# A change to a kernel

A Trainium2 kernel in raw Bass for eight cores. Each change is traced through the code before it is run; then its result is given, and at the end why.

## The inputs

From the reference program:

~~~python
kernel_name = 'mk_adaln_d1_jaxref_2048_dc5f6f'
~~~

The reference program's inputs, by name, type and shape, before any split over the cores:

~~~text
L0_attn_x: float32 [1, 8192, 2048]
L0_attn_Wq: float32 [2048, 2048]
L0_attn_Wk: float32 [2048, 2048]
L0_attn_Wv: float32 [2048, 2048]
L0_attn_Wo: float32 [2048, 2048]
L0_attn_bo: float32 [2048]
L0_attn_lq1: float32 [64]
L0_attn_lq2: float32 [64]
L0_attn_lk1: float32 [64]
L0_attn_lk2: float32 [64]
L0_ffn_w_gate: float32 [8192, 2048]
L0_ffn_w_up: float32 [8192, 2048]
L0_ffn_w_down: float32 [2048, 8192]
L0_c: float32 [1, 2048]
L0_wmod: float32 [2048, 12288]
~~~

## The kernel

This version passes the check below. Parts that the changes do not touch are left out, as marked.

~~~python
import numpy as np
import concourse.bass as bass
import concourse.mybir as mybir
from concourse.bass_utils import run_bass_kernel_spmd
F32 = mybir.dt.float32
BF16 = mybir.dt.bfloat16
I16 = mybir.dt.int16
FP8 = mybir.dt.float8e4
ALU = mybir.AluOpType
AF = mybir.ActivationFunctionType
AX = mybir.AxisListType
NCORE = 8
DIM = 2048
TOKC = 1024
NH = 16
D = 64
TWOH = 32
DI = 8192
LAM_INIT = 0.8 - 0.6 * float(np.exp(-0.3 * 12))
SCALE = D ** (-0.5)
EPS = 1e-5
QB = 128.0
C_FW = float(np.float32(1.0 / np.sqrt(DI)))
def _perm_qk():
    p = np.zeros(DIM, dtype=np.int64)
    for i in range(TWOH):
        pp, h = i // 16, i % 16
        for d in range(D):
            p[i * D + d] = h * 128 + 2 * d + pp
    return p
def _hadamard(n):
    h = np.array([[1.0]], dtype=np.float32)
    while h.shape[0] < n:
        h = np.block([[h, h], [h, -h]])
    return np.ascontiguousarray(h.astype(np.float32))
def build_program():
    nc = bass.Bass("TRN2", target_bir_lowering=False)
    def din(name, shape, dt=F32):
        return nc.dram_tensor(name, list(shape), dt, kind="ExternalInput").ap()
# ... lines 40 to 46 left out
    y = nc.dram_tensor("y", [DIM, TOKC], F32, kind="ExternalOutput").ap()
    x2scr = nc.dram_tensor("x2scr", [DIM, TOKC], F32, kind="Internal").ap()
    qscr = nc.dram_tensor("qscr", [DIM, TOKC], F32, kind="Internal").ap()
    kscr = nc.dram_tensor("kscr", [DIM, TOKC], F32, kind="Internal").ap()
    vscr = nc.dram_tensor("vscr", [TOKC, DIM], F32, kind="Internal").ap()
    tD = nc.dram_tensor("tD", [16 * 128, 8192], FP8, kind="Internal").ap()
    uscr = nc.dram_tensor("uscr", [4 * 128, 16384], F32, kind="Internal").ap()
    def sball(name, shape, dt=F32):
        return nc.sbuf_tensor(name, list(shape), dt).__enter__()
    AR = sball("AR", [128, 51968])
    CST = sball("CST", [128, 552])
# ... lines 58 to 70 left out
    PS = nc.psum_tensor("PS", [128, 4096], F32).__enter__()
    pbk = [PS[:, i * 512:(i + 1) * 512] for i in range(8)]
    def sem(name):
        return nc.semaphore(name).__enter__()
    KB = 256
    def arena(kb, cols):
        return AR[:, int(kb * KB):int(kb * KB) + cols]
    HHI = arena(0, 8192).bitcast(BF16)
    HLO = arena(32, 8192).bitcast(BF16)
    X = arena(64, 16384)
    NRING = 4
    def ring(n):
        return arena(128 + 8 * (n % NRING), 2048)
    def wbase(w):
        return 168 + 8 * (w % 4) if w < 48 else (112, 120, 96, 104)[w % 4]
    def whi(w):
        return arena(wbase(w), 1024).bitcast(BF16)
    def wlo(w):
        return arena(wbase(w) + 4, 1024).bitcast(BF16)
    PACC = arena(168, 2048)
    CROW = arena(176, 2048)[0:1, :]
    PROWA = arena(184, 1024)
    PROWB = arena(188, 1024)
    PSQ = [arena(192, 1024), arena(196, 1024)]
    GACC = [arena(64, 2048), arena(72, 2048), arena(80, 2048), arena(88, 2048)]
    def qkev(s):
        return arena(96 + 4 * (s % 3), 1024)
    Q2 = arena(64, 4096)
    K2 = arena(80, 4096)
    def vev(b):
        return arena(96 + 2 * (b % 3), 512)
    def ebuf(j):
        return arena(102 + 2 * (j % 4), 512)
    SHB = arena(110, 256)
    DBUF = arena(111, 256)
    DT = arena(112, 4096)
    AHI = arena(0, 8192).bitcast(BF16)
    ALO = arena(32, 8192).bitcast(BF16)
    def bdg(gr):
        return arena(64 + 8 * (gr % 2), 2048)
    def vgr(gr):
        return arena(80 + 8 * (gr % 2), 2048)
    def outs(j):
        return arena(102 + 2 * (j % 4), 512)
    def sqj(j):
        return arena(96 + 2 * (j % 3), 512)
    X2H = [arena(64, 8192), arena(168, 8192)]
    SACC = arena(160, 1024)
    QACC = arena(164, 1024)
    WSQ = arena(200, 512)
    BGATE = lamt[:, 32:48]
    WOU = [(fo, h) for fo in range(14) for h in range(2)]
    WOU += [(14, 0), (15, 0), (14, 1), (15, 1)]
    def x2c(fo, h):
        return X2H[h][:, fo * 512:(fo + 1) * 512]
    ROWA = [arena(112, 512), arena(16, 512)]
    ROWB = [arena(114, 512), arena(18, 512)]
    FTM = [arena(116, 512), arena(20, 512)]
    FACC = [arena(118, 1024), arena(22, 1024)]
    FDG = [arena(122, 512), arena(26, 512)]
    FM = [arena(124, 512), arena(28, 512)]
    SBC = [arena(126, 512), arena(200, 512)]
# ... lines 133 to 189 left out
    GVEC = [1, 0, 2, 3, 4, 5]
    ring_order = [("G", i) for i in range(32)] + [("W", 0), ("W", 1)]
    nm, ng = 0, 32
    WO_M = [3] * 12 + [2] * 2 + [0, 0]
    QK_T = [4] * 16 + [5] * 16
    QK_G = [3] * 8 + [2] * 20 + [0] * 4
# ... lines 196 to 209 left out
    for fo in range(16):
# ... lines 211 to 216 left out
    QK_SPILL = {pos[("W", s + 4)] + 1: s for s in range(30)}
    def ring_src(kind, i):
        if kind == "W":
            return wP[i * 128:(i + 1) * 128, :]
        if kind == "G":
            r = GVEC[i // 16] * 16 + i % 16
            return wmP[r * 128:(r + 1) * 128, :]
        src = (wgP, wuP, wdP)[i // 64]
        return src[(i % 64) * 128:(i % 64 + 1) * 128, :]
    def ring_wait(e, kind, i):
        n = pos[(kind, i)]
        e.wait_ge(ring_ld[n % NRING], 16 * (n // NRING + 1))
    def ring_slot(kind, i):
        return ring(pos[(kind, i)])
# ... lines 231 to 237 left out
        def qk_spill(s):
            dst = qscr if s < 16 else kscr
            fc = s % 16
            q.wait_ge(projev_done, 2 * s + 2)
            q.dma_start(out=dst[fc * 128:(fc + 1) * 128, :],
                        in_=qkev(s)).then_inc(qks_done[s % 3], 16)
        def v_spill(b):
            c, tp = b // 4, b % 4
            q.wait_ge(vev_done, b + 1)
            q.dma_start(
                out=vscr[tp * 256:(tp + 1) * 256, c * 256:(c + 1) * 256].rearrange(
                    "(b t) e -> t b e", t=128),
                in_=vev(b).rearrange("p (b e) -> p b e", b=2)).then_inc(vs_done[b % 3], 16)
        def qk_load(i):
            for j, (dst, src) in enumerate(((Q2, qscr), (K2, kscr))):
                for par in range(2):
                    t0 = i * 256 + par * 128
                    q.dma_start(
                        out=dst[64 * par:64 * par + 64, :].rearrange("p (i t) -> p i t", t=128),
                        in_=src.rearrange("(i d) t -> d i t", d=64)[:, :, t0:t0 + 128]
                    ).then_inc(qk_ld[2 * j + par], 16)
        def vg_load(gr):
            q.dma_start(
                out=vgr(gr).rearrange("p (g e) -> p g e", e=128),
                in_=vscr.rearrange("t (j e) -> (t j) e", e=128)[
                    gr * 2048:(gr + 1) * 2048, :].rearrange("(g p) e -> p g e", p=128)
            ).then_inc(vg_ld[gr % 2], 16)
        def xr_load(h, p):
            q.dma_start(
                out=X2H[h][:, p * 2048:(p + 1) * 2048].rearrange("p (c t) -> p c t", t=512),
                in_=xT[p * 512:(p + 1) * 512, h * 512:(h + 1) * 512].rearrange(
                    "(c p) t -> p c t", p=128)).then_inc(xr_ld[h][p], 16)
        def x2_spill(h, p, units):
            q.wait_ge(x2_done, units)
            q.dma_start(
                out=x2scr[p * 512:(p + 1) * 512, h * 512:(h + 1) * 512].rearrange(
                    "(c p) t -> p c t", p=128),
                in_=X2H[h][:, p * 2048:(p + 1) * 2048].rearrange("p (c t) -> p c t", t=512)
            ).then_inc(x2s_done[h][p], 16)
# ... lines 277 to 371 left out
        def mean(m):
            ring_wait(s_, "M", m)
            sl = ring_slot("M", m)
            s_.activation(sl, sl, AF.Abs, accum_out=redp[:, m:m + 1]).then_inc(mean_done, 1)
        def qk_evict(s, half):
            n = 2 * s + half
            s_.wait_ge(proj_done, n + 1)
            if s == 0:
                s_.wait_ge(hlo_done, 16)
            if half == 0 and s >= 3:
                s_.wait_ge(qks_done[s % 3], 16 * (s // 3))
            s_.activation(qkev(s)[:, half * 512:(half + 1) * 512], pbk[n % 4],
                          AF.Copy).then_inc(projev_done, 1)
        def v_evict(b):
            s_.wait_ge(v_done, b + 1)
            if b >= 3:
                s_.wait_ge(vs_done[b % 3], 16 * (b // 3))
            elif b == 0:
                for d in range(3):
                    s_.wait_ge(qks_done[d], 16 * (11 if d < 2 else 10))
            s_.activation(vev(b), pbk[b % 4], AF.Copy).then_inc(vev_done, 1)
        def sm_exp(i, hb):
            s_.wait_ge(smsub_done, 4 * i + 2 * hb + 2)
            for par in range(2):
                j = 4 * i + 2 * par + hb
                s_.activation(ebuf(j), ebuf(j), AF.Exp, scale=SCALE).then_inc(smexp_done, 1)
# ... lines 398 to 439 left out
        def a_hi(j):
            s_.wait_ge(tr_done, j + 1)
            s_.activation(
                AHI.rearrange("p (a t) -> p a t", t=1024)[:, :, j * 32:(j + 1) * 32],
                pbk[4 + j % 4].rearrange("p (t a) -> p a t", a=16),
                AF.Copy).then_inc(ahi_done, 1)
        def rms_root(j):
            rr = rmst[:, 80 + (j % 4) * 4:84 + (j % 4) * 4]
            s_.wait_ge(rms_rcp, j + 1)
            s_.activation(rr, rr, AF.Sqrt, scale=(1.0 - LAM_INIT) ** 2).then_inc(rms_sqrt, 1)
# ... lines 450 to 468 left out
        def x2_square(n):
            fo, h = WOU[n]
            s_.wait_ge(x2_done, n + 1)
            if n >= 1:
                s_.wait_ge(sacc_done, n)
            s_.activation(WSQ, x2c(fo, h), AF.Square).then_inc(x2sq_done, 1)
        s_.wait_ge(mv_ready, 6)
        for n, (fo, h) in enumerate(WOU):
# ... lines 477 to 486 left out
        def row_root(h):
            s_.wait_ge(ln_rcp, 2 + h)
            s_.activation(ROWA[h], ROWA[h], AF.Sqrt).then_inc(ln_sqrt, 1)
# ... lines 490 to 492 left out
    def at_pe(t):
        def stats_mm(ci):
            xc = X[:, ci * 1024:(ci + 1) * 1024]
            for half in range(2):
                t.matmul(pbk[half], ones128[:], xc[:, half * 512:(half + 1) * 512],
                         start=(ci == 0), stop=(ci == 15))
            t.wait_ge(sq_done, ci + 1)
            for half in range(2):
                mm = t.matmul(pbk[2 + half], ones128[:],
                              PSQ[ci % 2][:, half * 512:(half + 1) * 512],
                              start=(ci == 0), stop=(ci == 15))
            mm.then_inc(stat_mm, 1)
        def mv_sum(v, acc):
            t.wait_ge(gemv_done, 16 if v == 0 else 16 * v)
            if v >= 2:
                t.wait_ge(mv_ready, v - 1)
            else:
                t.wait_ge(stat_read, 1)
            bank = pbk[0] if v == 0 else pbk[6 + v % 2]
            for jb in range(16):
                mm = t.matmul(bank[:, jb:jb + 1], acc[:, jb * 128:(jb + 1) * 128],
                              ones128[:, 0:1], start=True, stop=True)
            mm.then_inc(mvsum_done, 1)
        def gemv_row(i):
            ci = i - 16
            ring_wait(t, "G", i)
            w = ring_slot("G", i)
            for nb in range(4):
                mm = t.matmul(pbk[4 + nb][0:1, :], cfm[:, ci:ci + 1],
                              w[:, nb * 512:(nb + 1) * 512], start=(ci == 0), stop=(ci == 15))
            mm.then_inc(gemvp_done, 1)
        def mv_turn():
            t.wait_ge(crow_a, 1)
            t.wait_ge(crow_v, 1)
            for jb in range(16):
                mm = t.matmul(pbk[1][:, jb:jb + 1], CROW[:, jb * 128:(jb + 1) * 128],
                              ones128[0:1, 0:1], start=True, stop=True)
            mm.then_inc(mvsum_done, 1)
# ... lines 531 to 568 left out
        SCORE_FIRST, SCORE_GROUP = 4, 24
# ... lines 570 to 616 left out
        def av(j):
# ... lines 618 to 625 left out
            for x in range(4):
                G = 4 * b + x
# ... lines 628 to 631 left out
        def tr(j):
            t.wait_ge(outs_done, j + 1)
            if j >= 4:
                t.wait_ge(ahi_done, j - 3)
                t.wait_ge(alo_done, j - 3)
            elif j == 0:
                t.wait_ge(smsub_done, 16)
            for x in range(4):
                mm = t.transpose(pbk[4 + j % 4][:, x * 128:(x + 1) * 128],
                                 outs(j)[:, x * 128:(x + 1) * 128], ident)
            mm.then_inc(tr_done, 1)
# ... lines 643 to 649 left out
        def ln2_sums(h):
            t.wait_ge(sacc_done, 30 + 2 * h)
            t.matmul(pbk[4 + 2 * h], ones128[:], SACC[:, h * 512:(h + 1) * 512],
                     start=True, stop=True)
            t.matmul(pbk[5 + 2 * h], ones128[:], QACC[:, h * 512:(h + 1) * 512],
                     start=True, stop=True).then_inc(ln2_mm, 1)
        def first_sums():
            ln2_sums(0)
            t.wait_ge(wm_red, 1)
            t.matmul(pbk[6][:, 0:3], ones128[:], redp[:, 192:195], start=True,
                     stop=True).then_inc(wm_mm, 1)
        for n, (fo, h) in enumerate(WOU):
# ... lines 662 to 672 left out
    def at_dve(v):
# ... lines 674 to 676 left out
        v.drain()
        v.tensor_reduce(lamt[:, 64:65], lamt[:, 0:64], axis=AX.X, op=ALU.add)
        v.drain()
        v.tensor_tensor(lamt[:, 0:64], lqk[:, 64:128], lqk[:, 192:256], op=ALU.mult)
        v.drain()
        v.tensor_reduce(lamt[:, 65:66], lamt[:, 0:64], axis=AX.X, op=ALU.add).then_inc(lam_sum, 1)
        v.wait_ge(lam_exp, 1)
        v.tensor_tensor(lamt[:, 68:69], lamt[:, 67:68], lamt[:, 66:67], op=ALU.subtract)
        v.drain()
        v.tensor_scalar(ppt[:, 0:1], lamt[:, 68:69], -LAM_INIT, None, op0=ALU.add)
        v.wait_ge(silu_c, 1)
        def gemv(i, acc):
            ci = i % 16
            ring_wait(v, "G", i)
            v.drain()
            w = ring_slot("G", i)
            if ci == 0:
                v.tensor_scalar(acc, w, cfm[:, 0:1], None, op0=ALU.mult).then_inc(gemv_done, 1)
            else:
                v.scalar_tensor_tensor(acc, w, cfm[:, ci:ci + 1], acc, op0=ALU.mult,
                                       op1=ALU.add).then_inc(gemv_done, 1)
        def mv_final(n):
            vec = GVEC[n]
# ... lines 700 to 702 left out
            if vec in (1, 4):
                v.tensor_scalar(mv, ps, 1.0, None, op0=ALU.add).then_inc(mv_ready, 1)
            elif vec in (0, 3):
                v.tensor_copy(mv, ps).then_inc(mv_ready, 1)
            else:
# ... lines 708 to 714 left out
                v.drain()
                v.scalar_tensor_tensor(mv, ga, -1.0, gb, op0=ALU.add,
                                       op1=ALU.mult).then_inc(mv_ready, 1)
                if vec == 2:
                    v.drain()
                    v.tensor_tensor(BGATE, mv, bofm, op=ALU.mult)
        def ln_rows(which, rowa, rowb, tm):
            v.tensor_scalar(tm, PS[:, 0:1024], 1.0 / DIM, None, op0=ALU.mult)
            st = v.tensor_scalar(rowa, PS[:, 1024:2048], 1.0 / DIM, EPS, op0=ALU.mult,
                                 op1=ALU.add)
            if which == 0:
                st.then_inc(stat_read, 1)
# ... lines 727 to 735 left out
        def xn(ci):
            xc = X[:, ci * 1024:(ci + 1) * 1024]
            v.tensor_tensor(xc, xc, PROWA, op=ALU.mult)
            v.drain()
            v.tensor_tensor(xc, xc, PROWB, op=ALU.add).then_inc(xn_done, 1)
        for i in range(16):
            gemv(i, PACC)
# ... lines 743 to 750 left out
        def w_lo(w):
            v.wait_ge(whi_done, w + 1)
            v.tensor_tensor(wlo(w), ring_slot("W", w), whi(w),
                            op=ALU.subtract).then_inc(wlo_done, 1)
# ... lines 755 to 757 left out
        for ci in range(16):
            v.wait_ge(hhi_done, ci + 1)
            v.scalar_tensor_tensor(HLO[:, ci * 1024:(ci + 1) * 1024],
                                   X[:, ci * 1024:(ci + 1) * 1024], mvec[:, ci:ci + 1],
                                   HHI[:, ci * 1024:(ci + 1) * 1024], op0=ALU.add,
                                   op1=ALU.subtract).then_inc(hlo_done, 1)
        w_lo(1)
# ... lines 765 to 772 left out
        def sm_front(j):
            i, par, hb = j // 4, (j // 2) % 2, j % 2
            bank = pbk[4 + 2 * par + hb]
            mx = rmst[:, 16 + (j % 4) * 16:32 + (j % 4) * 16]
            v.tensor_reduce(mx, bank.rearrange("p (g k) -> p g k", k=32), axis=AX.X, op=ALU.max)
            v.drain()
            v.tensor_tensor(ebuf(j).rearrange("p (g k) -> p g k", k=32),
                            bank.rearrange("p (g k) -> p g k", k=32),
                            mx.unsqueeze(2).broadcast_to((128, 16, 32)),
                            op=ALU.subtract).then_inc(smsub_done, 1)
        def sm_back(j):
            mx = rmst[:, 16 + (j % 4) * 16:32 + (j % 4) * 16]
            e3 = ebuf(j).rearrange("p (g k) -> p g k", k=32)
            v.wait_ge(smexp_done, 4 * (j // 4) + 2 * (j % 2) + (j // 2) % 2 + 1)
            v.tensor_reduce(mx, e3, axis=AX.X, op=ALU.add)
            v.drain()
            v.reciprocal(mx, mx)
# ... lines 790 to 795 left out
            v.scalar_tensor_tensor(DBUF.rearrange("p (g k) -> p g k", k=16),
                                   SHB.rearrange("p (g k) -> p g k", k=16), ppt[:, 0:1],
                                   e3[:, :, 0:16], op0=ALU.mult, op1=ALU.add)
            v.drain()
            v.transpose(DT[:, j * 256:(j + 1) * 256], DBUF).then_inc(dt_done, 1)
# ... lines 801 to 833 left out
        def a_lo(j):
            v.wait_ge(ahi_done, j + 1)
            v.tensor_tensor(
                ALO.rearrange("p (a t) -> p a t", t=1024)[:, :, j * 32:(j + 1) * 32],
                pbk[4 + j % 4].rearrange("p (t a) -> p a t", a=16),
                AHI.rearrange("p (a t) -> p a t", t=1024)[:, :, j * 32:(j + 1) * 32],
                op=ALU.subtract).then_inc(alo_done, 1)
        bd(0)
        bd(1)
        def rms_recip(j):
            ms = rmst[:, (j % 4) * 4:(j % 4) * 4 + 4]
            rr = rmst[:, 80 + (j % 4) * 4:84 + (j % 4) * 4]
            v.wait_ge(avsq_done, j + 1)
            v.tensor_scalar(rr, ms, 1.0 / 128.0, EPS, op0=ALU.mult, op1=ALU.add)
            v.drain()
            v.reciprocal(rr, rr).then_inc(rms_rcp, 1)
        def av_scale(j):
            rr = rmst[:, 80 + (j % 4) * 4:84 + (j % 4) * 4]
            v.wait_ge(rms_sqrt, j + 1)
            if j >= 4:
                v.wait_ge(tr_done, j - 3)
            v.tensor_tensor(outs(j).rearrange("p (g e) -> p g e", e=128),
                            pbk[j % 4].rearrange("p (g e) -> p g e", e=128),
                            rr.unsqueeze(2).broadcast_to((128, 4, 128)),
                            op=ALU.mult).then_inc(outs_done, 1)
# ... lines 859 to 871 left out
        def x2_evict(n):
# ... lines 873 to 877 left out
            v.scalar_tensor_tensor(x, pbk[n % 4], mvec[:, 32 + fo:33 + fo], x,
                                   op0=ALU.mult, op1=ALU.add).then_inc(x2_done, 1)
            v.drain()
            if fo == 0:
                v.tensor_copy(sa, x)
                v.wait_ge(x2sq_done, n + 1)
                v.tensor_copy(qa, WSQ).then_inc(sacc_done, 1)
            else:
                v.tensor_tensor(sa, sa, x, op=ALU.add)
                v.wait_ge(x2sq_done, n + 1)
                v.tensor_tensor(qa, qa, WSQ, op=ALU.add).then_inc(sacc_done, 1)
        for n, (fo, h) in enumerate(WOU[:30]):
            if h == 0 and fo < 14:
                w_lo(50 + fo)
            x2_evict(n)
            if n == 28:
                v.wait_ge(mean_done, 192)
                v.tensor_reduce(redp[:, 192:195],
                                redp[:, 0:192].rearrange("p (g k) -> p g k", k=64),
                                axis=AX.X, op=ALU.add).then_inc(wm_red, 1)
        v.wait_ge(wm_mm, 1)
        v.tensor_scalar(ppt[:, 1:4], pbk[6][:, 0:3], 1.0 / (DIM * DI), EPS, op0=ALU.mult,
                        op1=ALU.max)
        v.drain()
        v.reciprocal(ppt[:, 7:10], ppt[:, 1:4]).then_inc(wm_ready, 1)
        return x2_evict
    inv_dim = 1.0 / QB
    H2Q = [arena(0, 4096).bitcast(BF16), arena(16, 4096).bitcast(BF16)]
    TGU = arena(64, 4096).bitcast(BF16)
    TDN = arena(80, 2048).bitcast(FP8)
    RING = arena(104, 24576)
    GS = arena(96, 1024)
    SU = arena(100, 1024)
    def stage(t):
        return arena(32 + 8 * (t % 4), 2048)
    def stage16(t):
        return arena(32 + 8 * (t % 4), 1024).bitcast(I16)
    def tgu(k, which):
        if k < 4:
            return arena(128 + 8 * k + 4 * which, 1024).bitcast(BF16)
        s = (k % 2) * 2 + which
        return TGU[:, s * 2048:(s + 1) * 2048]
    def tdn(k):
        return TDN[:, (k % 4) * 2048:(k % 4) * 2048 + 2048]
    def gt(n):
        return arena(88 + 2 * (n % 2), 512)
    def vt(n):
        return arena(92 + 2 * (n % 2), 512)
    def slot(k, h):
        c = (k % 24) * 1024 + h * 512
        return RING[:, c:c + 512]
    gbank = [pbk[0], pbk[2]]
    ubank = [pbk[1], pbk[3]]
    NAHEAD = 6
    def hbank(n):
        return pbk[4 + n % 4] if n >= 2 * NAHEAD else pbk[6 + n % 2]
    def x16(h, c):
        return arena((64, 168)[h] + 8 * c, 1024).bitcast(I16)
    FCOL = colt[:, 0:4]
    UQ = arena(0, 16384)
    UQ5 = UQ.rearrange("p (a b c x) -> p a b c x", a=2, b=2, c=4)
    ZB = [arena(64, 8192).bitcast(BF16), arena(168, 8192).bitcast(BF16)]
    S16 = [arena(104, 2048).bitcast(I16), arena(112, 2048).bitcast(I16)]
    ABSB = arena(104, 4096)
    WDT = [arena(kb, 2048).bitcast(FP8) for kb in (120, 128, 136, 160)]
    XT = [arena(144, 1024), arena(148, 1024)]
    ACC = arena(152, 2048)
    QM = arena(96, 256)
    QS = arena(97, 256)
    QD = [arena(98, 256), arena(99, 256)]
    DG = arena(200, 256)
    YT = [arena(201, 256), arena(202, 256)]
    QCOL = colt[:, 4:6]
    aff_done = sem("aff_done")
    ln_done = sem("ln_done")
    lnm_done = sem("lnm_done")
    fmax_ready = sem("fmax_ready")
    ftr_done = sem("ftr_done")
    fdiag_ready = sem("fdiag_ready")
    fbc_done = sem("fbc_done")
    h2q_ready = sem("h2q_ready")
    stage_ld = [sem(f"stage_ld{i}") for i in range(4)]
    conv_done = sem("conv_done")
    clip_done = sem("clip_done")
    dst_done = [sem(f"dst_done{i}") for i in range(4)]
    g_done = sem("g_done")
    u_done = sem("u_done")
    scale_done = sem("scale_done")
    silu_done = sem("silu_done")
    prod_done = sem("prod_done")
    had_done = sem("had_done")
    even_done = sem("even_done")
    odd_done = sem("odd_done")
    lvl4_done = sem("lvl4_done")
    spill_done = [sem(f"spill_done{i}") for i in range(8)]
    uq_ld = [sem(f"uq_ld{i}") for i in range(4)]
    wd_ld = [sem(f"wd_ld{i}") for i in range(4)]
    xt_ld = [sem(f"xt_ld{i}") for i in range(2)]
    y_done = [sem(f"y_done{i}") for i in range(2)]
    lvl6_done = sem("lvl6_done")
    abs_done = sem("abs_done")
    fold_done = sem("fold_done")
    qmax_ready = sem("qmax_ready")
    qtr_done = sem("qtr_done")
    qdiag_ready = sem("qdiag_ready")
    qbc_done = sem("qbc_done")
    qmul_done = sem("qmul_done")
    z_ready = sem("z_ready")
    dn_done = sem("dn_done")
    dnev_done = sem("dnev_done")
    NB = 64
    NT = 3 * NB
    UN = [(k, 0) for k in range(NAHEAD)] + [(k, 1) for k in range(NAHEAD)]
    UN += [(k, h) for k in range(NAHEAD, NB) for h in range(2)]
    NPOS = {u: n for n, u in enumerate(UN)}
    ECNT, OCNT = [], []
    for n, (k, h) in enumerate(UN):
        ECNT.append((ECNT[-1] if n else 0) + (k % 2 == 0))
        OCNT.append((OCNT[-1] if n else 0) + (k % 2 == 1))
    def unit_tiles(n):
        k, h = UN[n]
        if k < NAHEAD and h == 0:
            return [(k + 1, 0), (k + 1, 1)] if k + 1 < NAHEAD else [(0, 2)]
        if k + 1 < NAHEAD:
            return [(k + 1, 2)] + ([(NAHEAD, 0)] if k + 2 == NAHEAD else [])
        if k + 1 == NAHEAD:
            return [(NAHEAD, 1)]
        if h == 0:
            return [(k, 2)] + ([(k + 1, 0)] if k + 1 < NB else [])
        return [(k + 1, 1)] if k + 1 < NB else []
    TILES = [(0, 0), (0, 1)]
    for n in range(2 * NB):
        TILES += unit_tiles(n)
    SEQ = {u: t for t, u in enumerate(TILES)}
    DSTORE = {SEQ[(k, 2)] + 4: k for k in range(NB)}
    def tile_src(t):
        k, which = TILES[t]
        return (wgP, wuP, wdP)[which][k * 128:(k + 1) * 128, :]
    def level_pairs(k):
        out = []
        for lv in (2, 3, 4):
            if (k + 1) % (1 << lv) == 0:
                half = 1 << (lv - 1)
                base = k + 1 - (1 << lv)
                for c in range(half):
                    out.append((lv, c, base + c, base + half + c))
        return out
    def slot1(k):
        c = (k % 24) * 1024
        return RING[:, c:c + 1024]
    def slots2(k):
        c = (k % 24) * 1024
        return RING[:, c:c + 2048]
    def pair_plan():
        due, queue = {}, []
        for n in range(2 * NB + 40):
            m = n - 2
            if 0 <= m < 2 * NB and UN[m][1] == 1 and UN[m][0] % 2 == 1:
                queue += level_pairs(UN[m][0])
            if queue:
                due[n] = queue.pop(0)
        return due
    PAIRS = pair_plan()
    NITER = max(PAIRS) + 1
    def spill_plan():
        plan, c4 = {}, 0
        for n in sorted(PAIRS):
            lv, c, ka, kb = PAIRS[n]
            if lv == 4:
                c4 += 1
                if c % 2 == 1:
                    after = min(3 * (n // 2) + 8, NT - 1)
                    plan.setdefault(after, []).append((c4, c // 2, ka - 1))
                    plan[after].append((c4, c // 2 + 4, kb - 1))
        return plan
    SPILLS = spill_plan()
    def emit_spill(q, count, piece, k):
        q.wait_ge(lvl4_done, count)
        for j in range(2):
            q.dma_start(
                out=uscr.rearrange("(q p) c -> p q c", p=128)[
                    :, :, (k + j) * 256:(k + j + 1) * 256],
                in_=slots2(k)[:, j * 1024:(j + 1) * 1024].rearrange(
                    "p (q t) -> p q t", q=4)).then_inc(spill_done[piece], 16)
    def emit_dstore(q, k):
        fo, sub = k // 4, k % 4
        q.wait_ge(clip_done, SEQ[(k, 2)] + 1)
        q.dma_start(out=tD[fo * 128:(fo + 1) * 128, sub * 2048:(sub + 1) * 2048],
                    in_=tdn(k)).then_inc(dst_done[k % 4], 16)
    def ffn_sp(q):
        q.wait_ge(wo_done, 32)
        for t in range(NT):
            if t >= 4:
                q.wait_ge(clip_done, t - 3)
            q.dma_start(out=stage(t), in_=tile_src(t)).then_inc(stage_ld[t % 4], 16)
            if t in DSTORE:
                emit_dstore(q, DSTORE[t])
            for count, piece, k in SPILLS.get(t, ()):
                emit_spill(q, count, piece, k)
        for t in range(NT, NT + 4):
            if t in DSTORE:
                emit_dstore(q, DSTORE[t])
        def wd_load(i):
            if i >= 64:
                return
            if i >= 4:
                q.wait_ge(dn_done, i - 3)
            q.dma_start(out=WDT[i % 4],
                        in_=tD[(i % 16) * 128:(i % 16 + 1) * 128, :]).then_inc(wd_ld[i % 4], 16)
        def xt_load(b):
            if b >= 16:
                return
            if b >= 2:
                q.wait_ge(y_done[b % 2], 16 * (b // 2))
            qi, f4 = b // 4, b % 4
            q.dma_start(
                out=XT[b % 2].rearrange("p (f t) -> p f t", t=256),
                in_=x2scr[f4 * 512:(f4 + 1) * 512,
                          qi * 256:(qi + 1) * 256].rearrange("(f p) t -> p f t", p=128)
            ).then_inc(xt_ld[b % 2], 16)
        for i in range(4):
            q.wait_ge(dst_done[i], 16 * (NB // 4))
        for i in range(8):
            q.wait_ge(spill_done[i], 32 * 4)
        for i in range(4):
            wd_load(i)
        for h in range(2):
            for p in range(4):
                q.wait_ge(x2s_done[h][p], 16)
        xt_load(0)
        xt_load(1)
        def y_store(b):
            qi, f4 = b // 4, b % 4
            q.wait_ge(dnev_done, 4 * b + 4)
            q.dma_start(
                out=y[f4 * 512:(f4 + 1) * 512,
                      qi * 256:(qi + 1) * 256].rearrange("(f p) t -> p f t", p=128),
                in_=XT[b % 2].rearrange("p (f t) -> p f t", t=256)
            ).then_inc(y_done[b % 2], 16)
        for i in range(64):
            wd_load(i + 4)
            if i % 4 == 0 and i >= 4:
                y_store(i // 4 - 1)
            if i % 4 == 2 and i >= 6:
                xt_load(i // 4 + 1)
        y_store(15)
        q.wait_ge(y_done[0], 16 * 8)
        q.wait_ge(y_done[1], 16 * 8)
    def ffn_act(s, row_root, x2_square):
        def conv(k, which):
            t = SEQ[(k, which)]
            s.wait_ge(stage_ld[t % 4], 16 * (t // 4 + 1))
            col = 7 + which
            s.activation(stage16(t), stage(t), AF.Identity,
                         scale=ppt[:, col:col + 1]).then_inc(conv_done, 1)
        def even_evict(n):
            k, h = UN[n]
            s.wait_ge(had_done, n + 1)
            if k >= 24:
                g, i = (k - 24) // 16, (k - 24) % 16
                s.wait_ge(spill_done[(i // 2) % 4 + 4 * (i >= 8)], 32 * (g + 1))
            s.activation(slot(k, h), hbank(n), AF.Copy).then_inc(even_done, 1)
        def affine(h, p):
            s.wait_ge(ln_done, 4 * h + p + 1)
            for ci in range(4 * p, 4 * p + 4):
                x = x2c(ci, h)
                s.activation(x, x, AF.Identity, bias=mvec[:, 48 + ci:49 + ci],
                             scale=mvec[:, 64 + ci:65 + ci]).then_inc(aff_done, 1)
        affine(0, 0)
        affine(0, 1)
        x2_square(31)
        affine(0, 2)
        affine(0, 3)
        s.wait_ge(wm_ready, 1)
        conv(0, 0)
        conv(0, 1)
        for k, which in unit_tiles(0):
            conv(k, which)
        row_root(1)
        for n in range(2 * NB + 2):
            if NAHEAD <= n < 2 * NB:
                for k, which in unit_tiles(n):
                    conv(k, which)
            m = n - 2
            if m >= 0 and UN[m][0] % 2 == 0:
                even_evict(m)
            if n < NAHEAD - 1:
                for k, which in unit_tiles(n + 1):
                    conv(k, which)
            if n < 2 * NB:
                s.wait_ge(scale_done, n + 1)
                s.activation(gt(n), gt(n), AF.Silu).then_inc(silu_done, 1)
            if n == 0:
                affine(1, 0)
            if n == 1:
                affine(1, 1)
            if n == 2:
                affine(1, 2)
                affine(1, 3)
        def uq_load(qi, c):
            s.dma_start(
                out=UQ.rearrange("p (g c x) -> p g c x", g=4, c=4)[:, :, c, :],
                in_=uscr[qi * 128:(qi + 1) * 128, :].rearrange(
                    "p (g c x) -> p g c x", g=4, c=4)[:, :, c, :]
            ).then_inc(uq_ld[c], 16)
        for i in range(8):
            s.wait_ge(spill_done[i], 32 * 4)
        s.wait_ge(u_done, 2 * NB)
        s.wait_ge(clip_done, NT)
        for c in range(4):
            uq_load(0, c)
        for qi in range(4):
            for c in range(4):
                s.wait_ge(lvl6_done, 4 * qi + c + 1)
                if c >= 1:
                    s.wait_ge(fold_done, 4 * qi + c)
                s.activation(ABSB.rearrange("p (g x) -> p g x", g=4),
                             UQ.rearrange("p (g c x) -> p g c x", g=4, c=4)[:, :, c, :],
                             AF.Abs).then_inc(abs_done, 1)
            if qi < 3:
                for c in range(4):
                    s.wait_ge(qmul_done, 4 * qi + c + 1)
                    uq_load(qi + 1, c)
    def ffn_pe(t):
        def fmax_turn(h):
            t.wait_ge(fmax_ready, h + 1)
            for j in range(4):
                mm = t.transpose(pbk[4][:, j * 128:(j + 1) * 128],
                                 FACC[h][:, j * 128:(j + 1) * 128], ident)
            mm.then_inc(ftr_done, 1)
        def fmax_spread(h):
            t.wait_ge(fdiag_ready, h + 1)
            for j in range(4):
                mm = t.matmul(pbk[5][:, j * 128:(j + 1) * 128], ones128[:],
                              FDG[h][:, j * 128:(j + 1) * 128], start=True, stop=True)
            mm.then_inc(fbc_done, 1)
        fmax_turn(0)
        fmax_spread(0)
        def gu(n):
            k, h = UN[n]
            for which, bank, done in ((0, gbank[n % 2], g_done), (1, ubank[n % 2], u_done)):
                if h == 0:
                    t.wait_ge(clip_done, SEQ[(k, which)] + 1)
                if n >= 2:
                    if n == 5 and which == 1:
                        fmax_spread(1)
                    if which == 0:
                        t.wait_ge(scale_done, n - 1)
                    else:
                        t.wait_ge(prod_done, n - 1)
                w = tgu(k, which)
                for ci in range(16):
                    if n in (0, NAHEAD) and which == 0 and ci % 4 == 0:
                        t.wait_ge(h2q_ready, 4 * h + ci // 4 + 1)
                    mm = t.matmul(bank[:, :], w[:, ci * 128:(ci + 1) * 128],
                                  H2Q[h][:, ci * 512:(ci + 1) * 512],
                                  start=(ci == 0), stop=(ci == 15))
                mm.then_inc(done, 1)
        def had(n):
            t.wait_ge(prod_done, n + 1)
            j = n - 2 if n < 2 * NAHEAD else n - 4
            if j >= 0 and n not in (2 * NAHEAD, 2 * NAHEAD + 1):
                if UN[j][0] % 2 == 0:
                    t.wait_ge(even_done, ECNT[j])
                else:
                    t.wait_ge(odd_done, OCNT[j])
            t.matmul(hbank(n), hadt, vt(n), start=True, stop=True).then_inc(had_done, 1)
        for n in range(2 * NB):
            if n == 5:
                fmax_turn(1)
            gu(n)
            if n >= 1:
                had(n - 1)
        had(2 * NB - 1)
        def qmax_transpose(qi):
            t.wait_ge(qmax_ready, qi + 1)
            for j in range(2):
                mm = t.transpose(pbk[4][:, j * 128:(j + 1) * 128],
                                 ACC[:, j * 128:(j + 1) * 128], ident)
            mm.then_inc(qtr_done, 1)
        def qmax_spread(qi):
            t.wait_ge(qdiag_ready, qi + 1)
            for j in range(2):
                mm = t.matmul(pbk[5][:, j * 128:(j + 1) * 128], ones128[:],
                              DG[:, j * 128:(j + 1) * 128], start=True, stop=True)
            mm.then_inc(qbc_done, 1)
        t.wait_ge(odd_done, NB)
        qmax_transpose(0)
        qmax_spread(0)
        for qi in range(4):
            z = ZB[qi % 2]
            for fo in range(16):
                i = qi * 16 + fo
                t.wait_ge(wd_ld[i % 4], 16 * (i // 4 + 1))
                if i >= 4:
                    t.wait_ge(dnev_done, i - 3)
                w = WDT[i % 4]
                for c in range(4):
                    if fo == 0:
                        t.wait_ge(z_ready, 4 * qi + c + 1)
                    for g in range(4):
                        for x in range(4):
                            kk = 16 * g + 4 * c + x
                            mm = t.matmul(pbk[i % 4][:, 0:256], w[:, kk * 128:(kk + 1) * 128],
                                          z[:, kk * 256:(kk + 1) * 256],
                                          start=(c == 0 and g == 0 and x == 0),
                                          stop=(c == 3 and g == 3 and x == 3))
                mm.then_inc(dn_done, 1)
                if qi < 3 and fo == 7:
                    qmax_transpose(qi + 1)
                if qi < 3 and fo == 8:
                    qmax_spread(qi + 1)
    def ffn_dve(v, x2_evict):
        def f0_read(h):
            v.wait_ge(ln2_mm, h + 1)
            v.tensor_scalar(FTM[h], pbk[4 + 2 * h], 1.0 / DIM, None, op0=ALU.mult)
            v.tensor_scalar(ROWA[h], pbk[5 + 2 * h], 1.0 / DIM, EPS, op0=ALU.mult, op1=ALU.add)
        def f0_rows(h):
            v.drain()
            v.tensor_tensor(ROWB[h], FTM[h], FTM[h], op=ALU.mult)
            v.drain()
            v.tensor_tensor(ROWA[h], ROWA[h], ROWB[h], op=ALU.subtract)
            v.drain()
            v.reciprocal(ROWA[h], ROWA[h]).then_inc(ln_rcp, 1)
            v.wait_ge(ln_sqrt, 2 + h)
            v.scalar_tensor_tensor(ROWB[h], FTM[h], -1.0, ROWA[h], op0=ALU.mult, op1=ALU.mult)
            v.drain()
        def f0_norm(h, p):
            v.wait_ge(x2s_done[h][p], 16)
            x4 = X2H[h][:, p * 2048:(p + 1) * 2048].rearrange("p (r t) -> p r t", t=512)
            sc = v.tensor_tensor(x4, x4, ROWA[h].unsqueeze(1).broadcast_to((128, 4, 512)),
                                 op=ALU.mult)
            if h == 1 and p >= 1:
                sc.then_inc(lnm_done, 1)
                return
            v.drain()
            v.tensor_tensor(x4, x4, ROWB[h].unsqueeze(1).broadcast_to((128, 4, 512)),
                            op=ALU.add).then_inc(ln_done, 1)
        def f0_max(h, part):
            v.wait_ge(aff_done, 16 * h + 8 * part + 8)
            v.tensor_reduce(FACC[h][:, part * 512:(part + 1) * 512],
                            X2H[h][:, part * 4096:(part + 1) * 4096].rearrange(
                                "p (c t) -> p t c", t=512),
                            axis=AX.X, op=ALU.max, apply_absolute_value=True)
        def f0_fold(h):
            v.drain()
            v.tensor_tensor(FACC[h][:, 0:512], FACC[h][:, 0:512], FACC[h][:, 512:1024],
                            op=ALU.max).then_inc(fmax_ready, 1)
        def f0_diag(h):
            v.wait_ge(ftr_done, h + 1)
            v.tensor_reduce(FCOL, pbk[4].rearrange("p (j c) -> p j c", c=128),
                            axis=AX.X, op=ALU.max)
            v.drain()
            for j in range(4):
                dg = v.tensor_scalar(FDG[h][:, j * 128:(j + 1) * 128], ident, FCOL[:, j:j + 1],
                                     None, op0=ALU.mult)
            dg.then_inc(fdiag_ready, 1)
        def f0_scale(h):
            v.wait_ge(fbc_done, h + 1)
            v.tensor_scalar(FM[h], pbk[5], EPS, None, op0=ALU.max)
            v.drain()
            v.reciprocal(SBC[h], FM[h])
            v.tensor_scalar(GS[:, h * 512:(h + 1) * 512], FM[h], ppt[:, 1:2], inv_dim,
                            op0=ALU.mult, op1=ALU.mult)
            v.tensor_scalar(SU[:, h * 512:(h + 1) * 512], FM[h], ppt[:, 2:3], inv_dim,
                            op0=ALU.mult, op1=ALU.mult)
            v.drain()
            v.tensor_scalar(SBC[h], SBC[h], QB, None, op0=ALU.mult)
            v.drain()
        def f0_quant(h, c):
            v.tensor_tensor(
                x16(h, c).rearrange("p (r t) -> p r t", t=512),
                X2H[h][:, c * 2048:(c + 1) * 2048].rearrange("p (r t) -> p r t", t=512),
                SBC[h].unsqueeze(1).broadcast_to((128, 4, 512)), op=ALU.mult)
            v.drain()
            v.tensor_scalar(H2Q[h][:, c * 2048:(c + 1) * 2048], x16(h, c), 127.0, None,
                            op0=ALU.min).then_inc(h2q_ready, 1)
        def clip(k, which):
            v.wait_ge(conv_done, SEQ[(k, which)] + 1)
            st = stage16(SEQ[(k, which)])
            if which == 2:
                if k >= 4:
                    v.wait_ge(dst_done[k % 4], 16 * (k // 4))
                v.tensor_scalar(tdn(k), st, 1.0, -1.0, op0=ALU.min,
                                op1=ALU.max, saturate=False).then_inc(clip_done, 1)
            else:
                if k >= NAHEAD:
                    v.wait_ge(u_done, NPOS[(k - 2, 1)] + 1)
                v.tensor_scalar(tgu(k, which), st, 1.0, -1.0, op0=ALU.min,
                                op1=ALU.max).then_inc(clip_done, 1)
        f0_read(0)
        f0_rows(0)
        x2_evict(30)
        f0_norm(0, 0)
        f0_norm(0, 1)
        x2_evict(31)
        f0_norm(0, 2)
        f0_norm(0, 3)
        f0_max(0, 0)
        f0_max(0, 1)
        f0_fold(0)
        f0_read(1)
        f0_diag(0)
        clip(0, 0)
        clip(0, 1)
        f0_scale(0)
        for c in range(4):
            f0_quant(0, c)
        v.drain()
        for n in range(NITER):
            h = UN[n][1] if n < 2 * NB else 0
            if 1 <= n <= 2 * NB:
                m = n - 1
                v.wait_ge(u_done, m + 1)
                v.wait_ge(silu_done, m + 1)
                if m >= 2:
                    v.wait_ge(had_done, m - 1)
                v.tensor_tensor(vt(m), gt(m), ubank[m % 2][:, :],
                                op=ALU.mult).then_inc(prod_done, 1)
            m = n - 2
            if 0 <= m < 2 * NB and UN[m][0] % 2 == 1:
                km, hm = UN[m]
                v.wait_ge(had_done, m + 1)
                v.wait_ge(even_done, ECNT[NPOS[(km - 1, hm)]])
                v.tensor_tensor(slot(km, hm), slot(km - 1, hm), hbank(m), op=ALU.subtract)
                v.tensor_tensor(slot(km - 1, hm), slot(km - 1, hm), hbank(m),
                                op=ALU.add).then_inc(odd_done, 1)
            if n == 5:
                f0_diag(1)
            if n < 2 * NB:
                for kt, which in unit_tiles(n):
                    clip(kt, which)
            if n == 0:
                f0_rows(1)
                f0_norm(1, 0)
            elif n == 1:
                f0_norm(1, 1)
                f0_norm(1, 2)
                f0_norm(1, 3)
            elif n == 2:
                f0_max(1, 0)
            elif n == 3:
                f0_max(1, 1)
                f0_fold(1)
            elif n == 5:
                f0_scale(1)
                for c in range(4):
                    f0_quant(1, c)
            if n in PAIRS:
                lv, c, ka, kb = PAIRS[n]
                A, B = slot1(ka), slot1(kb)
                v.drain()
                v.tensor_tensor(A, A, B, op=ALU.add)
                v.drain()
                bt = v.scalar_tensor_tensor(B, B, -2.0, A, op0=ALU.mult, op1=ALU.add)
                if lv == 4:
                    bt.then_inc(lvl4_done, 1)
            if n < 2 * NB:
                v.wait_ge(g_done, n + 1)
                v.tensor_tensor(gt(n), gbank[n % 2][:, :], GS[:, h * 512:(h + 1) * 512],
                                op=ALU.mult).then_inc(scale_done, 1)
        def dn_evict(i):
            qi, fo = i // 16, i % 16
            b = i // 4
            v.wait_ge(dn_done, i + 1)
            if i % 4 == 0:
                v.wait_ge(xt_ld[b % 2], 16 * (b // 2 + 1))
            v.tensor_tensor(YT[i % 2], pbk[i % 4][:, 0:256], QD[qi % 2], op=ALU.mult)
            v.drain()
            xo = XT[b % 2][:, (fo % 4) * 256:(fo % 4 + 1) * 256]
            v.scalar_tensor_tensor(xo, YT[i % 2], mvec[:, 80 + fo:81 + fo], xo,
                                   op0=ALU.mult, op1=ALU.add).then_inc(dnev_done, 1)
        def fold(qi, c):
            v.wait_ge(abs_done, 4 * qi + c + 1)
            if c == 0:
                if qi >= 1:
                    v.wait_ge(qtr_done, qi)
                v.tensor_tensor(ACC, ABSB[:, 0:2048], ABSB[:, 2048:4096],
                                op=ALU.max).then_inc(fold_done, 1)
            else:
                v.tensor_tensor(ABSB[:, 0:2048], ABSB[:, 0:2048], ABSB[:, 2048:4096],
                                op=ALU.max)
                v.drain()
                v.tensor_tensor(ACC, ACC, ABSB[:, 0:2048],
                                op=ALU.max).then_inc(fold_done, 1)
        for qi in range(4):
            prev = 16 * (qi - 1)
            for c in range(4):
                v.wait_ge(uq_ld[c], 16 * (qi + 1))
                v.tensor_tensor(UQ5[:, :, 0, c, :], UQ5[:, :, 0, c, :], UQ5[:, :, 1, c, :],
                                op=ALU.add)
                v.drain()
                v.scalar_tensor_tensor(UQ5[:, :, 1, c, :], UQ5[:, :, 1, c, :], -2.0,
                                       UQ5[:, :, 0, c, :], op0=ALU.mult, op1=ALU.add)
                v.drain()
                if c >= 1:
                    fold(qi, c - 1)
                if qi >= 2 and c == 0:
                    dn_evict(prev - 2)
                elif qi >= 1 and c >= 1:
                    dn_evict(prev + (0, 0, 2, 4)[c])
                v.tensor_tensor(UQ5[:, 0, :, c, :], UQ5[:, 0, :, c, :], UQ5[:, 1, :, c, :],
                                op=ALU.add)
                v.drain()
                v.scalar_tensor_tensor(UQ5[:, 1, :, c, :], UQ5[:, 1, :, c, :], -2.0,
                                       UQ5[:, 0, :, c, :], op0=ALU.mult,
                                       op1=ALU.add).then_inc(lvl6_done, 1)
                if qi >= 2 and c == 0:
                    dn_evict(prev - 1)
                elif qi >= 1 and c >= 1:
                    dn_evict(prev + (0, 1, 3, 5)[c])
            fold(qi, 3)
            v.drain()
            for w in (1024, 512, 256):
                mx = v.tensor_tensor(ACC[:, 0:w], ACC[:, 0:w], ACC[:, w:2 * w], op=ALU.max)
                if w > 256:
                    v.drain()
            mx.then_inc(qmax_ready, 1)
            if qi >= 1:
                dn_evict(prev + 6)
            v.wait_ge(qtr_done, qi + 1)
            v.tensor_reduce(QCOL, pbk[4][:, 0:256].rearrange("p (j c) -> p j c", c=128),
                            axis=AX.X, op=ALU.max)
            v.drain()
            for j in range(2):
                dg = v.tensor_scalar(DG[:, j * 128:(j + 1) * 128], ident, QCOL[:, j:j + 1],
                                     None, op0=ALU.mult)
            dg.then_inc(qdiag_ready, 1)
            if qi >= 1:
                dn_evict(prev + 7)
                dn_evict(prev + 8)
            v.wait_ge(qbc_done, qi + 1)
            sur = SU[:, qi * 256:(qi + 1) * 256]
            v.tensor_tensor(QM, pbk[5][:, 0:256], sur, op=ALU.mult)
            v.drain()
            v.tensor_scalar(QM, QM, C_FW, EPS, op0=ALU.mult, op1=ALU.max)
            v.drain()
            v.reciprocal(QS, QM)
            v.tensor_scalar(QD[qi % 2], QM, ppt[:, 3:4], inv_dim, op0=ALU.mult, op1=ALU.mult)
            v.drain()
            v.scalar_tensor_tensor(QS, QS, QB * C_FW, sur, op0=ALU.mult, op1=ALU.mult)
            v.drain()
            if qi >= 2:
                v.wait_ge(dn_done, 16 * (qi - 1))
            elif qi == 0:
                for j in range(4):
                    v.wait_ge(dst_done[j], 16 * (NB // 4))
            z5 = ZB[qi % 2].rearrange("p (g c x) -> p g c x", g=4, c=4)
            for c in range(4):
                s16 = S16[c % 2].rearrange("p (g x) -> p g x", g=4)
                for a in range(2):
                    qm = v.tensor_tensor(
                        s16[:, 2 * a:2 * a + 2, :].rearrange("p g (i t) -> p g i t", t=256),
                        UQ5[:, a, :, c, :].rearrange("p g (i t) -> p g i t", t=256),
                        QS.unsqueeze(1).unsqueeze(1).broadcast_to((128, 2, 4, 256)),
                        op=ALU.mult)
                qm.then_inc(qmul_done, 1)
                v.drain()
                v.tensor_scalar(z5[:, :, c, :], s16, 127.0, None,
                                op0=ALU.min).then_inc(z_ready, 1)
                if qi >= 1:
                    dn_evict(prev + 9 + c)
                    if c == 3:
                        dn_evict(prev + 13)
        dn_evict(46)
        dn_evict(47)
        for i in range(48, 64):
            dn_evict(i)
    def ffn_pool(g):
        for p in range(1, 4):
            g.wait_ge(lnm_done, p)
            x4 = X2H[1][:, p * 2048:(p + 1) * 2048].rearrange("p (r t) -> p r t", t=512)
            g.tensor_tensor(x4, x4, ROWB[1].unsqueeze(1).broadcast_to((128, 4, 512)),
                            op=ALU.add).then_inc(ln_done, 1)
    with nc.Block() as blk:
        @blk.gpsimd
        def _(g):
            ffn_pool(g)
        @blk.sync
        def _(q):
            at_sp(q)
            ffn_sp(q)
        @blk.scalar
        def _(s):
            row_root, x2_square = at_act(s)
            ffn_act(s, row_root, x2_square)
        @blk.tensor
        def _(t):
            at_pe(t)
            ffn_pe(t)
        @blk.vector
        def _(v):
            x2_evict = at_dve(v)
            ffn_dve(v, x2_evict)
    return nc
def _tile_rows(w):
    return np.ascontiguousarray(
        w.reshape(64, 128, 16, 128).transpose(0, 3, 2, 1).reshape(64 * 128, 2048))
def _tile_out(w):
    return w.reshape(16, 128, 16, 128).transpose(0, 3, 2, 1).reshape(16 * 128, 2048)
def _tile_cols(w):
    return w.reshape(8, 256, 2, 8, 128).transpose(0, 2, 4, 3, 1).reshape(16 * 128, 2048)
# ... lines 1580 to 1619 left out
~~~

## The check

Each version is built for the chip and then run in the instruction-level simulator with its race detector on. The run must end, and the outputs must be finite and agree with the reference within bounds. A version can fail by a data race, a semaphore race, a deadlock, NaN or inf, wrong values, a read of memory that it has not written, or a refusal by the build. The simulator fills memory that was never written with NaN and refuses most reads of bytes that still belong to an earlier tile.

## Change 1, to the kernel above

~~~diff
--- before.py
+++ after.py
@@ -971,6 +971,7 @@
     lvl4_done = sem("lvl4_done")
     spill_done = [sem(f"spill_done{i}") for i in range(8)]
     uq_ld = [sem(f"uq_ld{i}") for i in range(4)]
+    uq0_ld = [sem(f"uq0_ld{i}") for i in range(4)]
     wd_ld = [sem(f"wd_ld{i}") for i in range(4)]
     xt_ld = [sem(f"xt_ld{i}") for i in range(2)]
     y_done = [sem(f"y_done{i}") for i in range(2)]
@@ -1181,11 +1182,18 @@
                     "p (g c x) -> p g c x", g=4, c=4)[:, :, c, :]
             ).then_inc(uq_ld[c], 16)
         for i in range(8):
-            s.wait_ge(spill_done[i], 32 * 4)
+            s.wait_ge(spill_done[i], 32 * 3)
         s.wait_ge(u_done, 2 * NB)
         s.wait_ge(clip_done, NT)
-        for c in range(4):
-            uq_load(0, c)
+        for g in range(3):
+            s.dma_start(out=UQ[:, g * 4096:(g + 1) * 4096],
+                        in_=uscr[0:128, g * 4096:(g + 1) * 4096]).then_inc(uq0_ld[g], 16)
+        s.wait_ge(lvl4_done, 32)
+        s.dma_start(out=UQ[:, 12288:16384].rearrange("p (k t) -> p k t", t=256),
+                    in_=RING[:, 0:16384].rearrange("p (k t) -> p k t", t=1024)[:, :, 0:256]
+                    ).then_inc(uq0_ld[3], 16)
+        for i in range(8):
+            s.wait_ge(spill_done[i], 32 * 4)
         for qi in range(4):
             for c in range(4):
                 s.wait_ge(lvl6_done, 4 * qi + c + 1)
@@ -1283,9 +1291,9 @@
                                           start=(c == 0 and g == 0 and x == 0),
                                           stop=(c == 3 and g == 3 and x == 3))
                 mm.then_inc(dn_done, 1)
-                if qi < 3 and fo == 7:
+                if qi < 3 and fo == (9 if qi == 0 else 7):
                     qmax_transpose(qi + 1)
-                if qi < 3 and fo == 8:
+                if qi < 3 and fo == (10 if qi == 0 else 8):
                     qmax_spread(qi + 1)
     def ffn_dve(v, x2_evict):
         def f0_read(h):
@@ -1460,16 +1468,25 @@
                 v.drain()
                 v.tensor_tensor(ACC, ACC, ABSB[:, 0:2048],
                                 op=ALU.max).then_inc(fold_done, 1)
+        for a in range(2):
+            ge, go = (UQ[:, (2 * a + b) * 4096:(2 * a + b + 1) * 4096] for b in range(2))
+            v.wait_ge(uq0_ld[2 * a], 16)
+            v.wait_ge(uq0_ld[2 * a + 1], 16)
+            v.tensor_tensor(ge, ge, go, op=ALU.add)
+            v.drain()
+            v.scalar_tensor_tensor(go, go, -2.0, ge, op0=ALU.mult, op1=ALU.add)
+            v.drain()
         for qi in range(4):
             prev = 16 * (qi - 1)
             for c in range(4):
-                v.wait_ge(uq_ld[c], 16 * (qi + 1))
-                v.tensor_tensor(UQ5[:, :, 0, c, :], UQ5[:, :, 0, c, :], UQ5[:, :, 1, c, :],
-                                op=ALU.add)
-                v.drain()
-                v.scalar_tensor_tensor(UQ5[:, :, 1, c, :], UQ5[:, :, 1, c, :], -2.0,
-                                       UQ5[:, :, 0, c, :], op0=ALU.mult, op1=ALU.add)
-                v.drain()
+                if qi >= 1:
+                    v.wait_ge(uq_ld[c], 16 * qi)
+                    v.tensor_tensor(UQ5[:, :, 0, c, :], UQ5[:, :, 0, c, :], UQ5[:, :, 1, c, :],
+                                    op=ALU.add)
+                    v.drain()
+                    v.scalar_tensor_tensor(UQ5[:, :, 1, c, :], UQ5[:, :, 1, c, :], -2.0,
+                                           UQ5[:, :, 0, c, :], op0=ALU.mult, op1=ALU.add)
+                    v.drain()
                 if c >= 1:
                     fold(qi, c - 1)
                 if qi >= 2 and c == 0:
~~~

### Trace

1. The diff, hunk by hunk.
 - Four semaphores `uq0_ld[0..3]` are added.
 - ACT tail: the `spill_done[i]` wait drops from 128 to 96. The four `uq_load(0, c)` calls become three loads of `uscr[0:128]` into UQ quarters, plus one SBUF-to-SBUF copy from `RING` behind `lvl4_done >= 32`. The 128 wait follows these.
 - PE: for qi 0 the transpose and spread move from fo 7 and 8 to fo 9 and 10.
 - DVE: the first butterfly for qi 0 becomes two whole-quarter passes on `uq0_ld`. The per-c form stays for qi >= 1 with the `uq_ld` threshold lowered by 16.

2. `uq0_ld`: each element gets one increment of 16, and DVE waits for 16 on each. For a=0 it waits on 0 and 1, and for a=1 on 2 and 3. `uq_ld[c]` now receives only the loads of qi 1 to 3, so `16 * qi` gives 16, 32, 48. The counts agree.

3. Are the loaded bytes the right ones? `emit_spill` puts unit k into columns `k*256`, so quarter g holds k = 16g to 16g+15. Columns 0 to 12287 are k 0 to 47, the first three groups of sixteen. The last quarter is k 48 to 63. `k % 24` gives slots 0 to 15, each 1024 columns wide, and tokens 0 to 255 are the first 256 columns of each slot. That matches `RING[:, 0:16384]` viewed as (16, 1024) and cut to 256. Partition is dim 0 on both sides, so the DMA patterns are legal.

4. Is the new butterfly the same sum? In `UQ5`, g = 2a+b, and the old code paired b=0 with b=1. The new pairs are quarters (0,1) and (2,3). `ge` becomes ge+go, and then go becomes -2go+ge, the difference. `v.drain()` stands between the writes and their readers. The values match.

5. What does `spill_done[i] >= 96` prove? Each piece gets two DMAs of 16 per group, so group 0 ends at 32, group 1 at 64, group 2 at 96 and group 3 at 128. The intended meaning of 96 is that group 2 has landed. That holds only if no group 3 increment on that semaphore can be issued before group 2 is known to have landed.

6. Which earlier waits provide that? `even_evict` waits only for k >= 24.
 - k 24 to 39: g=0, so 32 on pieces 0 to 7.
 - k 40 to 55: g=1, so 64 on pieces 0 to 7.
 - k 56 to 62 even: g=2, i = 0 to 6, so 96 on pieces 0 to 3 only.

 For pieces 0 to 3 the group 2 landing precedes the evictions that feed group 3. For pieces 4 to 7 no engine waits for 96 before the new tail wait.

7. Can another chain order group 3's issue after group 2's landing on pieces 4 to 7? Group 2 `(4, c)` pairs start at n = 103: unit (47,1) is n 95, pairs queue at 97, and six lower pairs come first. They run to n 110. Their spills go out behind stage tiles `3*(n//2)+8`, about 161 to 173. Group 3 pairs start from m = 127, queue at n 129 and run lv4 at n 135 to 142; the tile is capped at `NT-1` = 191. Between these, SP waits on `clip_done`, `lvl4_done`, and nothing about spills. Slots 16 to 23, which hold k 40 to 47, are never reused by a later unit, so no reader forces that landing.

8. Does the SP queue itself order them? The Trainium skill's DMA page says completion is not FIFO per issuing engine, and that two DMAs in flight on one semaphore can fill a count before the earlier has landed. So `spill_done[4..7]` at 96 can be met by part of group 2 plus group 3 increments. ACT's wait stands after its n loop and has no ordering with group 3's increments, which SP issues once `lvl4_done` reaches 26 and up. This is a wait that different increments can meet. If it passes early, the load of quarter 2 reads `uscr` bytes still in flight.

9. Does `s.wait_ge(lvl4_done, 32)` repair this? It comes after the three loads and counts DVE work, not DMA landings. The later 128 wait also comes after the loads. Neither helps.

10. The copy out of `RING`: who else touches slots 0 to 15, at 104 to 168 KB? The group 3 spills read them, which is harmless. `ABSB` at 104 KB is written by ACT after `lvl6_done`, which follows DVE's wait on `uq0_ld[3]`. `ACC` at 152 KB and `S16` come later on DVE, after the same wait.

11. SP's `wd_load(0..3)` writes `WDT` at 120, 128, 136 and 160 KB, and `xt_load` writes 144 to 152 KB. Before them SP waits for `dst_done`, `spill_done` 128 and (for xt) `x2s_done`. None of these names `uq0_ld[3]`. The copy is issued by ACT on another queue, so these writes can meet its read of slots 4 and up (slot 4 starts at 104+16 = 120 KB). This is a second fault, an unordered SBUF read and write. Previously only the spills read these slots by DMA, and the 128 wait covered them.

12. Is UQ at 0 to 64 KB free at the new loads? `u_done` 128 covers H2Q and `clip_done` NT covers the stage area, both ahead of the loads. ZB[0] starts at 64 KB. This closes.

13. PE move, checked for a cycle. During qi 1 DVE evicts 0 to 5 before `qmax_ready`. PE at fo 9 needs `dnev_done` 6, which those give. DVE then evicts 6, needing `dn_done` 7, and waits for the transpose. PE at fo 10 needs 7, which is evict 6. DVE evicts 7 and 8 need `dn_done` 9, already posted, and the spread follows. There is no cycle. Banks 4 and 5 are not the down-projection banks 0 to 3.

14. Weighing. The arithmetic and the wait cycle are sound. Two orderings are missing: the 96 threshold on pieces 4 to 7, and the `WDT`/`XT` loads against the `RING` copy. The semaphore fault is met first: group 3's increments land before SP passes its 128 wait and issues any `wd_load`. The data race would come later. The forecast is a semaphore race, with a data race the main alternative.

Verdict before the run: it fails with a semaphore race (chance of passing: 7 in 100).

### Result

The version failed with a data race.

~~~text
RaceCondition: Single-core race (core 0)
WRITE(AR) without proper synchronization with prior op READ(AR) that updates uq0_ld3 to 16, but this WRITE only waited on uq0_ld3 >= 0. Both are SDMA packets (numbered per (queue, engine) ring, over the whole run, in the order their producers registered them): prior is packets on HWDGE queue of Activation (qActDynamicHW) engines 0,1,2,3,4,5,6,7,8,9,10,11,12,13,14,15 (#3 on engine 0); current is packets on HWDGE queue of SP (qSPDynamicHW) engines 0,1,2,3,4,5,6,7,8,9,10,11,12,13,14,15 (#773 on engine 0): different DMA queues, and nothing but a waited semaphore orders packets across queues. Remed [cut]
Prior Instruction I-4115 : ACT DMACopy out=[dt.float32@AR_set+12288:[[51968, 128], [256, 16], [1, 256]]] in=[dt.float32@AR_set+26624:[[51968, 128], [1024, 16], [1, 256]]] queue=qActDynamicHW mode=Copy oob_is_err=True cce_op=AluOpType.bypass single_packet=False ant_dge_precooked=False  update:S[uq0_ld3]+=16
Current Instruction I-1636 :  SP DMACopy out=[dt.float8e4@AR_set+122880:[[207872, 128], [1, 8192]]] in=[dt.float8e4@tD_set:[[8192, 128], [1, 8192]]] queue=qSPDynamicHW mode=Copy oob_is_err=True cce_op=AluOpType.bypass single_packet=False ant_dge_precooked=True  update:S[wd_ld0]+=16
~~~

## Trying a fix

Step 11 found it. Prior I-4115 is ACT's copy from `RING` (104 KB) that posts `uq0_ld3`; current I-1636 is `wd_load(0)`, which writes `WDT[0]` at byte 122880, or 120 KB, having waited only for `uq0_ld3 >= 0`. The message is cut at "Remed". SP must wait for 16 before `wd_load(0)`; that also covers `xt_load`.

~~~diff
--- before.py
+++ after.py
@@ -1101,4 +1101,5 @@
         for i in range(8):
             q.wait_ge(spill_done[i], 32 * 4)
+        q.wait_ge(uq0_ld[3], 16)
         for i in range(4):
             wd_load(i)
~~~

The wait covers the copy's whole read before SP writes any `WDT` or `XT` buffer. `uq0_ld[3]` gets one increment of 16, from a copy whose waits are fed by SP's earlier work, so no cycle forms. ABSB, ACC and S16 are written behind DVE's own wait. The 96 threshold of step 8 stays: the failing run passed the 128 waits with no semaphore report. A later report on it, or another hidden overlap, is the remaining risk. Chance of passing: 87 in 100.

The patched version passed the check.

The pass confirms the missing order between ACT's copy and SP's later loads, and bears out leaving the 96 threshold alone; the patched version was not run on a chip. The patch cures the fault and keeps every part of the change. It gives up only an overlap: the `WDT` and `XT` loads can no longer start while the copy is in flight.

## Why change 1 failed

By the Trainium skill's DMA page, nothing orders packets of different queues except a completion semaphore that the later queue has waited for, itself or through another engine that did, and only the full 16 means the data has moved. In the kernel before the change, the spills alone still read these slots by DMA, and SP's `32 * 4` waits covered them. A chip can be harmed too: weights could replace values before they reach UQ. Whether the timing meets there is not known.

The trace in hindsight. Step 11 found the reported pair; step 14 ranked it below a semaphore fault that does not hold. Step 7's "SP waits on `clip_done`, `lvl4_done`, and nothing about spills" is true of the lines, but the step missed what the `clip_done` wait proves. Step 8's "can be met by part of group 2 plus group 3 increments" is false, because it used only half of the DMA page. The page also says that a DMA's semaphore increment is a strongly ordered write, which lands after every earlier write from that SDMA engine. With it fall step 8's claim that quarter 2 could be read in flight, and step 14's "Two orderings are missing": only the one of step 11 is.

Group 2's spills follow tiles 164, 167, 170 and 173 (step 7's 161 is wrong). They and the later stage loads span 128 partitions, so all 16 engines. Group 3's spills all follow tile 191, whose load waits for `clip_done` 188. Through `conv`, loads up to tile 187 have then fully landed, and so have the group 2 spills before them. ACT's own `clip_done` NT wait gives the same before quarter 2 is read. The patched version keeps the 96 threshold and passes.

To carry over. When a DMA on another queue newly reads a buffer that later loads reuse, check that the reusing queue waits for that DMA's semaphore, or for something that another engine posts after such a wait. Before calling a shared DMA count ambiguous, check whether a later awaited load on the same queue, spread over all 16 engines, already proves that the earlier ones landed before the DMAs whose increments could fill the count are issued.
